# A change to a kernel

A Trainium2 kernel in Tile for eight cores. Each change is traced through the code before it is run; then its result is given, and at the end why.

## The reference

~~~python
import numpy as np
import jax
import jax.numpy as jnp
def _softmax(x, axis=-1):
    return jax.nn.softmax(x, axis=axis)
def _gelu(x):
    return jax.nn.gelu(x, approximate=True)
def _silu(x):
    return jax.nn.silu(x)
def _sigmoid(x):
    return jax.nn.sigmoid(x)
def _layernorm(x, axis=-1, eps=1e-05):
    m = jnp.mean(x, axis=axis, keepdims=True)
    v = jnp.var(x, axis=axis, keepdims=True)
    return (x - m) / jnp.sqrt(v + eps)
def _scatter_add(tgt, idx, src, axis=0):
    return tgt.at[idx].add(src)
def _segment_sum(src, seg, n):
    return jax.ops.segment_sum(src, seg, n)
kernel_name = 'mk_adaln_d1_jaxref_r8_c2e7fd'
def setup_float32(seed: int=0):
    np.random.seed(seed)
    _w = jnp.asarray
    def _L0_attn_setup():
        import jax, jax.numpy as jnp
        import numpy as np
        B, L, C = (2, 512, 128)
        H, WIN = (16, 128)
        D = C // H
        key = jax.random.key(0)
        ks = jax.random.split(key, 9)
        s = 0.02
        return {'x': jax.random.normal(ks[0], (B, L, C), jnp.float32), 'wq': jax.random.normal(ks[1], (C, C), jnp.float32) * s, 'bq': jnp.zeros((C,), jnp.float32), 'wk': jax.random.normal(ks[2], (C, C), jnp.float32) * s, 'bk': jnp.zeros((C,), jnp.float32), 'wv': jax.random.normal(ks[3], (C, C), jnp.float32) * s, 'bv': jnp.zeros((C,), jnp.float32), 'wo': jax.random.normal(ks[4], (C, C), jnp.float32) * s, 'bo': jnp.zeros((C,), jnp.float32)}
    _L0_attn_in = _L0_attn_setup()
    def _L0_ffn_setup():
        import jax, jax.numpy as jnp
        import numpy as np
        W_SCALE = 0.02
        TOP_K = 2
        key = jax.random.key(0)
        ks = jax.random.split(key, 5)
        B, S, H, I, E = (2, 128, 128, 512, 8)
        return {'x': jax.random.normal(ks[0], (B, S, H), dtype=jnp.float32), 'gate': jax.random.normal(ks[1], (H, E), dtype=jnp.float32) * W_SCALE, 'experts_w1': jax.random.normal(ks[2], (E, H, I), dtype=jnp.float32) * W_SCALE, 'experts_w2': jax.random.normal(ks[3], (E, I, H), dtype=jnp.float32) * W_SCALE, 'experts_w3': jax.random.normal(ks[4], (E, H, I), dtype=jnp.float32) * W_SCALE}
    _L0_ffn_in = _L0_ffn_setup()
    _L0_c = _w((lambda *s: np.random.randn(*s).astype(np.float32) * 0.05)(8, 128))
    _L0_wmod = _w((lambda *s: np.random.randn(*s).astype(np.float32) * 0.05)(128, 6 * 128) * 128 ** (-0.5))
    _d = {'L0_attn_x': _L0_attn_in['x'], 'L0_attn_wq': _L0_attn_in['wq'], 'L0_attn_bq': _L0_attn_in['bq'], 'L0_attn_wk': _L0_attn_in['wk'], 'L0_attn_bk': _L0_attn_in['bk'], 'L0_attn_wv': _L0_attn_in['wv'], 'L0_attn_bv': _L0_attn_in['bv'], 'L0_attn_wo': _L0_attn_in['wo'], 'L0_attn_bo': _L0_attn_in['bo'], 'L0_ffn_gate': _L0_ffn_in['gate'], 'L0_ffn_experts_w1': _L0_ffn_in['experts_w1'], 'L0_ffn_experts_w2': _L0_ffn_in['experts_w2'], 'L0_ffn_experts_w3': _L0_ffn_in['experts_w3'], 'L0_c': _L0_c, 'L0_wmod': _L0_wmod}
    _x0 = _d['L0_attn_x']
    _d['L0_attn_x'] = jax.random.normal(jax.random.fold_in(jax.random.key(0), 1), (8, 256, 128), dtype=_x0.dtype)
    del _x0
    return _d
def reference_float32(L0_attn_x, L0_attn_wq, L0_attn_bq, L0_attn_wk, L0_attn_bk, L0_attn_wv, L0_attn_bv, L0_attn_wo, L0_attn_bo, L0_ffn_gate, L0_ffn_experts_w1, L0_ffn_experts_w2, L0_ffn_experts_w3, L0_c, L0_wmod):
    def _L0_attn_ref(x, wq, bq, wk, bk, wv, bv, wo, bo):
        import jax, jax.numpy as jnp
        import numpy as np
        B, L, C = (2, 512, 128)
        H, WIN = (16, 128)
        D = C // H
        b, l, c = x.shape
        nb = l // WIN
        def heads(t):
            return t.reshape(b, l, H, D).transpose(0, 2, 1, 3)
        q = heads(x @ wq + bq)
        k = heads(x @ wk + bk)
        v = heads(x @ wv + bv)
        kp = jnp.pad(k, ((0, 0), (0, 0), (WIN, WIN), (0, 0)))
        vp = jnp.pad(v, ((0, 0), (0, 0), (WIN, WIN), (0, 0)))
        idx = np.arange(nb)[:, None] * WIN + np.arange(3 * WIN)[None, :]
        kb = kp[:, :, idx]
        vb = vp[:, :, idx]
        qb = q.reshape(b, H, nb, WIN, D)
        scores = jnp.einsum('bhnqd,bhnkd->bhnqk', qb, kb) / float(np.sqrt(D))
        r = np.arange(WIN)[:, None]
        col = np.arange(3 * WIN)[None, :]
        band = jnp.asarray(np.abs(col - r - WIN) <= WIN)
        scores = jnp.where(band, scores, -jnp.inf)
        probs = jax.nn.softmax(scores, axis=-1)
        out = jnp.einsum('bhnqk,bhnkd->bhnqd', probs, vb)
        out = out.reshape(b, H, l, D).transpose(0, 2, 1, 3).reshape(b, l, c)
        return out @ wo + bo
    def _L0_ffn_ref(x, gate, experts_w1, experts_w2, experts_w3):
        import jax, jax.numpy as jnp
        import numpy as np
        W_SCALE = 0.02
        TOP_K = 2
        E = experts_w1.shape[0]
        router_logits = jnp.einsum('bsh,he->bse', x, gate)
        routing_weights, selected = jax.lax.top_k(router_logits, TOP_K)
        routing_weights = jax.nn.softmax(routing_weights, axis=-1)
        onehot = jax.nn.one_hot(selected, E, dtype=x.dtype)
        tok_w = jnp.einsum('bsk,bske->bse', routing_weights, onehot)
        g = jnp.einsum('bsh,ehi->ebsi', x, experts_w1)
        u = jnp.einsum('bsh,ehi->ebsi', x, experts_w3)
        hid = jax.nn.silu(g) * u
        eo = jnp.einsum('ebsi,eih->ebsh', hid, experts_w2)
        out = jnp.einsum('ebsh,bse->bsh', eo, tok_w)
        return out
    x = L0_attn_x
    mod = (_silu(L0_c) @ L0_wmod).reshape(L0_c.shape[0], 6, 1, -1)
    sa, ca, ga, sb, cb, gb = (mod[:, 0], mod[:, 1], mod[:, 2], mod[:, 3], mod[:, 4], mod[:, 5])
    ga = (2 * (ga >= 0) - 1) * jnp.maximum(jnp.abs(ga), 0.25)
    gb = (2 * (gb >= 0) - 1) * jnp.maximum(jnp.abs(gb), 0.25)
    h = _layernorm(x, axis=-1) * (1 + ca) + sa
    x = x + ga * _L0_attn_ref(h, L0_attn_wq, L0_attn_bq, L0_attn_wk, L0_attn_bk, L0_attn_wv, L0_attn_bv, L0_attn_wo, L0_attn_bo)
    h = _layernorm(x, axis=-1) * (1 + cb) + sb
    x = x + gb * _L0_ffn_ref(h, L0_ffn_gate, L0_ffn_experts_w1, L0_ffn_experts_w2, L0_ffn_experts_w3)
    return x
_drawn_inputs = setup_float32
def setup_float32(seed=0):
    import zlib
    import numpy as np
    out = dict(_drawn_inputs(seed))
    spreads = {'L0_attn_bq': (0.0, 0.8),
     'L0_attn_bk': (0.0, 0.8),
     'L0_attn_bv': (0.0, 0.8),
     'L0_attn_bo': (0.0, 0.323)}
    factors = {'L0_attn_wq': 8.0,
     'L0_attn_wk': 8.0,
     'L0_attn_wv': 8.0,
     'L0_attn_wo': 8.0,
     'L0_ffn_gate': 8.0,
     'L0_ffn_experts_w1': 8.0,
     'L0_ffn_experts_w2': 8.0,
     'L0_ffn_experts_w3': 8.0}
    for name, (base, spread) in spreads.items():
        noise = np.random.default_rng([zlib.crc32(name.encode()), seed]).standard_normal(out[name].shape)
        drawn = base * np.exp(spread * noise) if base else spread * noise
        out[name] = jnp.asarray(drawn.astype(out[name].dtype))
    for name, factor in factors.items():
        out[name] = (out[name] * factor).astype(out[name].dtype)
    return out
def setup_inputs():
    return {k: jnp.asarray(v).astype(jnp.bfloat16) for k, v in setup_float32(0).items()}
def reference(**inputs):
    out = reference_float32(**{k: v.astype(jnp.float32) for k, v in inputs.items()})
    return jax.tree.map(lambda v: v.astype(jnp.bfloat16), out)
~~~

## The kernel

This version passes the check below.

~~~python
from contextlib import ExitStack
import ml_dtypes
import numpy as np
import concourse.bass as bass
import concourse.tile as tile
from concourse import mybir
from concourse.libnrt import PhysicalAddress, get_dma_mask_from_physical, logical_to_physical_core_id
dt = mybir.dt
BF, F16, F32 = dt.bfloat16, dt.float16, dt.float32
AF = mybir.ActivationFunctionType
OP = mybir.AluOpType
SAFE = 1e-30
ALL = ("core_a", "core_b", "hbm")
def input_shard_spec():
    return {"L0_attn_x": (ALL, None, None), "L0_c": (ALL, None)}
C_ID, C_MJ, C_ON, C_MM, C_LO, C_N = 0, 128, 132, 260, 516, 772
def _consts():
    t = np.zeros((128, C_N), np.float32)
    i = np.arange(128)
    t[:, C_ID:C_ID + 128] = np.eye(128)
    for j in range(4):
        t[:, C_ON + 32 * j + 8 * j:C_ON + 32 * j + 8 * j + 8] = 1.0
        t[:, C_MJ + j] = (i % 32) // 8 == j
    t[:, C_MM:C_MM + 128] = i[:, None] <= i[None, :]
    t[:, C_MM + 128:C_MM + 256] = i[:, None] >= i[None, :]
    t[:, C_LO:C_LO + 128] = i[:, None] >= i[None, :]
    t[:, C_LO + 128:C_LO + 256] = i[:, None] <= i[None, :]
    t[64:, C_MM:C_MM + 64] = t[64:, C_MM + 192:C_MM + 256]
    return t.astype(ml_dtypes.bfloat16)
def _counts():
    q = np.arange(256)
    r = np.concatenate([np.zeros(256), np.where(q < 128, 128 - q, q - 127)])
    return r[None].astype(ml_dtypes.bfloat16)
def kernel(tc: tile.TileContext, ins: dict, outs: list) -> None:
    nc = tc.nc
    V, S, G, T = nc.vector, nc.scalar, nc.gpsimd, nc.tensor
    out = outs[0]
    I = {k[3:]: v[:] for k, v in ins.items()}
    cdram = nc.inline_tensor(_consts(), name="ktable")
    sdram = nc.inline_tensor(np.repeat(np.eye(128, 4), 128, axis=1).astype(ml_dtypes.bfloat16), name="kselect")
    ndram = nc.inline_tensor(_counts(), name="kcounts")
    with ExitStack() as st:
        sb = st.enter_context(tc.tile_pool(name="sb", bufs=1))
        pp = st.enter_context(tc.tile_pool(name="pp", bufs=1, space=bass.MemoryType.PSUM))
        def t_(name, shape, d=F32):
            return sb.tile(shape, d, name=name)
        def bank(name, shape):
            return pp.tile(shape, F32, name=name, tag="bank", bufs=7)
        every = [t_("every%d" % t, [128, 8, 128], BF) for t in range(2)]
        okall = t_("okall", [128, 8, 1], BF)
        far = [nc.dram_tensor("far%d" % t, [8, 16, 1024], BF) for t in range(2)]
        cc = st.enter_context(tc.collective(replica_groups=[list(range(8))], shared_outs=[e[:] for e in every] + [okall[:]] + [f[:, :, :] for f in far], sems=5))
        st.enter_context(tc.manual_schedule())
        col = lambda a: a.rearrange("(k o) -> k o", o=1)
        row = lambda a: a.rearrange("(o k) -> o k", o=1)
        xi = t_("xi", [128, 2, 128], BF)
        nc.sync.dma_start(xi[:], I["attn_x"].rearrange("b (p t) c -> p (b t) c", t=2))
        ccol = t_("ccol", [128, 1], BF)
        nc.sync.dma_start(ccol[:], I["c"].rearrange("o k -> k o"))
        wmod = t_("wmod", [128, 768], BF)
        nc.sync.dma_start(wmod[:], I["wmod"])
        kt = t_("kt", [128, C_N], BF)
        nc.sync.dma_start(kt[:], cdram[:, :])
        wqkv = t_("wqkv", [128, 4, 128], BF)
        for i, n in enumerate(("wk", "wq", "wv")):
            nc.sync.dma_start(wqkv[:, i], I["attn_" + n])
        bcol = t_("bcol", [128, 2], BF)
        for i, n in enumerate(("bk", "bq")):
            nc.sync.dma_start(bcol[:, i:i + 1], col(I["attn_" + n]))
        bvrow = t_("bvrow", [1, 128], BF)
        nc.sync.dma_start(bvrow[:], row(I["attn_bv"]))
        cnt = t_("cnt", [1, 512], BF)
        nc.sync.dma_start(cnt[:], ndram[:, :])
        bocol = t_("bocol", [128, 1], BF)
        nc.sync.dma_start(bocol[:], col(I["attn_bo"]))
        nc.sync.dma_start(wqkv[:, 3], I["attn_wo"])
        xs = t_("xs", [128, 2, 128], BF)
        nc.sync.dma_start(xs[:], I["attn_x"].rearrange("b (t p) c -> p (b t) c", t=2))
        gate = t_("gate", [128, 8], BF)
        nc.sync.dma_start(gate[:], I["ffn_gate"])
        w1 = t_("w1", [128, 8, 512], BF)
        w3 = t_("w3", [128, 8, 512], BF)
        w2 = t_("w2", [128, 8, 4, 128], BF)
        for e in range(0, 8, 4):
            r, r2 = slice(e, e + 4), slice(4 - e, 8 - e)
            nc.sync.dma_start(w2[:, r2], I["ffn_experts_w2"][r2].rearrange("e (p q) h -> p e q h", q=4))
            nc.sync.dma_start(w1[:, r], I["ffn_experts_w1"][r].rearrange("e h i -> h e i"))
            nc.sync.dma_start(w3[:, r], I["ffn_experts_w3"][r].rearrange("e h i -> h e i"))
        sel = t_("sel", [128, 512], BF)
        nc.sync.dma_start(sel[:], sdram[:, :])
        warm = t_("warm", [128, 512], BF)
        V.memset(warm[:], 0.0)
        mhalf = t_("mhalf", [128, 2])
        V.memset(mhalf[:], -0.5)
        onesr = t_("onesr", [1, 256], BF)
        V.memset(onesr[:], 1.0)
        onesb = t_("onesb", [128, 128], BF)
        G.memset(onesb[:], 1.0)
        vm = t_("vm", [128, 2, 4 * 136], BF)
        G.memset(vm[:], 0.0)
        rwb = t_("rwb", [128, 128], BF)
        G.memset(rwb[:], 0.0)
        io = t_("io", [128, 8])
        G.iota(io[:], pattern=[[1, 8]], base=0, channel_multiplier=0, allow_small_or_imprecise_dtypes=True)
        pnd = pp.tile([128, 2, 256], F32, name="pnd", tag="nd", bufs=1)
        def dummy(n, w=256):
            for _ in range(n):
                T.matmul(pnd[:].rearrange("p a q -> p (a q)")[:, 0:w], lhsT=warm[:, 0:128], rhs=warm[:, 0:w], start=True, stop=True)
        dummy(16)
        def warm_up(n, dst, w=128):
            for _ in range(n):
                T.matmul(dst, lhsT=warm[:, 0:128], rhs=warm[:, 0:w], start=True, stop=True, skip_group_check=True)
        def stats(srcs, mv):
            s6 = t_("s6", [128, len(srcs), 6])
            for k, src in enumerate(srcs):
                V.bn_stats(s6[:, k], src)
            for k in range(len(srcs)):
                V.bn_aggr(mv[:, k], s6[:, k])
        def rsqrt(mv, n):
            rs = t_("rs", [128, n])
            V.tensor_scalar(out=rs[:], in0=mv[:, 0:n, 1], scalar1=1e-5, scalar2=None, op0=OP.add)
            G.tensor_tensor(out=rs[:], in0=rs[:], in1=mhalf[:, 0:n], op=OP.pow)
            return rs
        def normed(src, mv, k, rs):
            hn = t_("hn", [128, 128], F16)
            V.tensor_scalar(out=hn[:], in0=src, scalar1=mv[:, k, 0:1], scalar2=rs[:, k:k + 1], op0=OP.subtract, op1=OP.mult)
            return hn
        sb_tile = sb.tile
        uid = [0]
        def t_(name, shape, d=F32):
            uid[0] += 1
            return sb_tile(shape, d, name="%s_%d" % (name, uid[0]))
        mv1 = t_("mv1", [128, 2, 2])
        stats([xi[:, t] for t in range(2)], mv1)
        rs1 = rsqrt(mv1, 2)
        th = t_("th", [128, 1])
        S.activation(th[:], ccol[:], AF.Tanh, scale=0.5)
        scf = t_("scf", [128, 1])
        c2 = t_("c2", [128, 1])
        V.tensor_scalar(out=c2[:], in0=ccol[:], scalar1=0.5, scalar2=None, op0=OP.mult)
        V.scalar_tensor_tensor(out=scf[:], in0=th[:], scalar=1.0, in1=c2[:], op0=OP.add, op1=OP.mult)
        sch = t_("sch", [128, 2], BF)
        V.tensor_copy(out=sch[:, 0:1], in_=scf[:])
        V.tensor_tensor(out=sch[:, 1:2], in0=scf[:], in1=sch[:, 0:1], op=OP.subtract)
        pm = bank("pm", [128, 6])
        for i in range(6):
            for s in range(2):
                T.matmul(pm[:, i:i + 1], lhsT=wmod[:, 128 * i:128 * i + 128], rhs=sch[:, s:s + 1], start=s == 0, stop=s == 1)
        hn1 = [normed(xi[:, t], mv1, t, rs1) for t in range(2)]
        mod = t_("mod", [128, 6])
        V.tensor_copy(out=mod[:], in_=pm[:])
        V.tensor_scalar(out=mod[:, 1::3], in0=mod[:, 1::3], scalar1=1.0, scalar2=None, op0=OP.add)
        idf = t_("idf", [128, 128])
        S.copy(idf[:], kt[:, C_ID:C_ID + 128])
        mj = t_("mj", [128, 4])
        S.mul(mj[:], kt[:, C_MJ:C_MJ + 4], float(1.0 / np.sqrt(8.0)))
        bqk = t_("bqk", [128, 2])
        S.copy(bqk[:], bcol[:])
        hT = t_("hT", [128, 256], F16)
        kT = t_("kT", [128, 256], F16)
        qm = t_("qm", [128, 4, 256], F16)
        pts = [bank("pt", [128, 128]) for t in range(2)]
        for t in range(2):
            T.matmul(pts[t][:], lhsT=hn1[t][:], rhs=kt[:, C_ID:C_ID + 128], start=True, stop=True)
        hTv = hT[:].rearrange("c (p t) -> c t p", t=2)
        V.tensor_scalar(out=hTv[:, 0], in0=pts[0][:], scalar1=mod[:, 1:2], scalar2=mod[:, 0:1], op0=OP.mult, op1=OP.add)
        S.activation(hTv[:, 1], pts[1][:], AF.Identity, scale=mod[:, 1:2], bias=mod[:, 0:1])
        dummy(2, 512)
        pqs, pks = [None, None], [None, None]
        def proj_in(i, t):
            p = bank("pi", [128, 128])
            T.matmul(p[:], lhsT=wqkv[:, i], rhs=hT[:, 128 * t:128 * t + 128], start=True, stop=True)
            (pks, pqs)[i][t] = p
        def kcopy(t):
            S.activation(kT[:, 128 * t:128 * t + 128], pks[t][:], AF.Identity, bias=bqk[:, 0:1])
        def qmask(t, lo, hi):
            n = hi - lo
            V.scalar_tensor_tensor(out=qm[:, :, 128 * t + lo:128 * t + hi],
                                   in0=pqs[t][:, lo:hi].rearrange("c (o q) -> c o q", o=1).to_broadcast([128, 4, n]),
                                   scalar=bqk[:, 1:2], in1=mj[:].rearrange("c (j o) -> c j o", o=1).to_broadcast([128, 4, n]),
                                   op0=OP.add, op1=OP.mult)
        gc = t_("gc", [128, 3])
        sg2 = t_("sg2", [128, 2])
        ga2 = mod[:, 2::3]
        V.tensor_scalar(out=sg2[:], in0=ga2, scalar1=0.0, scalar2=2.0, op0=OP.is_ge, op1=OP.mult)
        V.tensor_scalar(out=sg2[:], in0=sg2[:], scalar1=1.0, scalar2=None, op0=OP.subtract)
        V.tensor_tensor(out=gc[:, 0:2], in0=ga2, in1=sg2[:], op=OP.mult)
        V.scalar_tensor_tensor(out=gc[:, 0:2], in0=gc[:, 0:2], scalar=0.25, in1=sg2[:], op0=OP.max, op1=OP.mult)
        proj_in(0, 0)
        kcopy(0)
        proj_in(1, 0)
        qmask(0, 64, 128)
        proj_in(0, 1)
        kcopy(1)
        proj_in(1, 1)
        dummy(2, 512)
        qmask(0, 0, 64)
        qmask(1, 0, 128)
        gs = t_("gs", [128, 2, 3], BF)
        dg = t_("dg", [128, 6, 128], BF)
        G.tensor_tensor(out=gc[:, 2:3], in0=gc[:, 0:1], in1=bocol[:], op=OP.mult)
        G.tensor_copy(out=gs[:, 0], in_=gc[:])
        G.tensor_tensor(out=gs[:, 1], in0=gc[:], in1=gs[:, 0], op=OP.subtract)
        def diag(lo, hi):
            V.tensor_tensor(out=dg[:, lo:hi], in0=kt[:, C_ID:C_ID + 128].rearrange("p (o c) -> p o c", o=1).to_broadcast([128, hi - lo, 128]),
                            in1=gs[:].rearrange("p a (b o) -> p (a b) o", o=1)[:, lo:hi].to_broadcast([128, hi - lo, 128]), op=OP.mult)
        ex = t_("ex", [128, 4, 4, 2, 4, 64], BF)
        rden = t_("rden", [128, 256])
        aT = t_("aT", [128, 256], F16)
        QR = [slice(64 * w, 64 * w + 64) for w in range(4)]
        def score(w, dummies=0):
            qb = w // 2
            if w == 3:
                tl = [bank("ps", [128, 4, 64]) for _ in range(4)]
                for g in range(4):
                    pr = slice(32 * g, 32 * g + 32)
                    T.matmul(tl[g][:], lhsT=kT[pr, 128:256], rhs=qm[pr, :, QR[3]], start=True, stop=True, skip_group_check=True)
                return tl
            tl = [bank("ps", [128, 2, 4, 64]) for g in range(4)]
            warm_up(dummies, tl[0][:].rearrange("p a j q -> p (a j q)"), 512)
            for g in range(4):
                pr = slice(32 * g, 32 * g + 32)
                T.matmul(tl[g][:, 0], lhsT=kT[pr, 128 * qb:128 * qb + 128], rhs=qm[pr, :, QR[w]], start=True, stop=True,
                         skip_group_check=True)
            for g in range(4):
                pr = slice(32 * g, 32 * g + 32)
                if w == 0:
                    T.matmul(tl[g][0:64, 1], lhsT=kT[pr, 128:192], rhs=qm[pr, :, QR[0]], start=True, stop=True, skip_group_check=True,
                             tile_position=(32 * g, 0))
                    T.matmul(tl[g][64:128, 1], lhsT=kT[pr, 64:128], rhs=qm[pr, :, QR[3]], start=True, stop=True, skip_group_check=True,
                             tile_position=(32 * g, 64))
                else:
                    kb = 1 - qb
                    T.matmul(tl[g][:, 1], lhsT=kT[pr, 128 * kb:128 * kb + 128], rhs=qm[pr, :, QR[w]], start=True, stop=True,
                             skip_group_check=True)
            return tl
        def exps(w, tl):
            if w == 3:
                for g in range(4):
                    S.activation(ex[:, 3, g, 0], tl[g][:], AF.Exp)
                return
            for g in range(4):
                S.activation(ex[:, w, g], tl[g][:], AF.Exp)
        def mask(w, gs=slice(0, 4)):
            e = ex[:, w, gs, 1]
            V.tensor_tensor(out=e, in0=e, in1=kt[:, C_MM + 64 * w:C_MM + 64 * w + 64].rearrange("p (a b q) -> p a b q", a=1, b=1)
                            .to_broadcast([128, gs.stop - gs.start, 4, 64]), op=OP.mult)
        def av(qs, sl, kp, kb, qw, stop):
            n = len(qs)
            r = slice(64 * qs[0], 64 * qs[0] + 64 * n)
            for j in range(4):
                for k in range(2):
                    for g in range(4):
                        lh = vm[kp, kb, 128 * j + 32 * g:128 * j + 32 * g + 32] if k == 0 else kt[kp, C_ON + 32 * j:C_ON + 32 * j + 32]
                        T.matmul(pnd[32 * g:32 * g + 32, k, r], lhsT=lh, rhs=ex[kp, qw:qw + n, g, sl, j], start=False,
                                 stop=stop and j == 3, skip_group_check=True, tile_position=(kp.start, 32 * g))
        KA, KL, KH = slice(0, 128), slice(0, 64), slice(64, 128)
        def norm_a(lo, hi):
            r = slice(lo, hi)
            V.reciprocal(rden[:, r], pnd[:, 1, r])
            V.tensor_tensor(out=aT[:, r], in0=pnd[:, 0, r], in1=rden[:, r], op=OP.mult)
        def value():
            pv = pnd[:, 0].rearrange("p (b c) -> p b c", b=2)
            for kb in range(2):
                T.matmul(pv[:, kb], lhsT=hT[:, 128 * kb:128 * kb + 128], rhs=wqkv[:, 2], start=True, stop=False)
                T.matmul(pv[:, kb], lhsT=onesr[:, 0:128], rhs=bvrow[:], start=False, stop=True)
            for kb in range(2):
                V.tensor_copy(
                    out=vm[:, kb].rearrange("p (j x) -> p j x", x=136)[:, :, 0:128].rearrange("p j (g y) -> p j g y", y=32)[:, :, :, 0:8],
                    in_=pv[:, kb].rearrange("p (g j d) -> p j g d", g=4, j=4))
        tl1 = score(1)
        exps(1, tl1)
        diag(0, 6)
        value()
        tl0 = score(0)
        exps(0, tl0)
        mask(1)
        pg = bank("pg", [128, 384])
        warm_up(1, pg[:], 384)
        for i in range(2):
            T.matmul(pg[:], lhsT=onesb[:], rhs=dg[:, 3 * i:3 * i + 3].rearrange("p a c -> p (a c)"), start=i == 0, stop=i == 1)
        T.matmul(pnd[:].rearrange("p a q -> p (a q)"), lhsT=onesr[:, 0:128], rhs=cnt[:], start=True, stop=False, skip_group_check=True)
        av([1], 1, KA, 1, 1, False)
        av([1], 0, KA, 0, 1, True)
        tl2 = score(2)
        exps(2, tl2)
        gg = t_("gg", [128, 3, 128])
        V.tensor_copy(out=gg[:].rearrange("p a c -> p (a c)"), in_=pg[:])
        gbb = t_("gbb", [128, 128], BF)
        G.tensor_copy(out=gbb[:], in_=gg[:, 1])
        wog = t_("wog", [128, 128], F16)
        G.tensor_tensor(out=wog[:], in0=wqkv[:, 3], in1=gg[:, 0], op=OP.mult)
        xb = t_("xb", [128, 2, 128])
        G.tensor_tensor(out=xb[:, 0], in0=xs[:, 0], in1=gg[:, 2], op=OP.add)
        G.tensor_tensor(out=xb[:, 1], in0=xs[:, 1], in1=gg[:, 2], op=OP.add)
        gatef = t_("gatef", [128, 8])
        G.tensor_copy(out=gatef[:], in_=gate[:])
        w2g = t_("w2g", [128, 4, 4, 128], BF)
        def scale_w2(e, h):
            r = slice(2 * h, 2 * h + 2)
            G.tensor_tensor(out=w2g[:, e - 4, r], in0=w2[:, e, r],
                            in1=gbb[:].rearrange("p (o c) -> p o c", o=1).to_broadcast([128, 2, 128]), op=OP.mult)
        for h in range(4):
            scale_w2(4 + h // 2, h % 2)
        h2b = [t_("h2b", [128, 128], BF) for t in range(2)]
        h2f = [t_("h2f", [128, 128]) for t in range(2)]
        x2 = [t_("x2", [128, 128]) for t in range(2)]
        rwt = [t_("rwt", [128, 8]) for t in range(2)]
        def proj(t):
            py = bank("py", [128, 512])
            if t == 0:
                warm_up(1, py[:], 512)
            T.matmul(py[:, 0:128], lhsT=aT[:, 128 * t:128 * t + 128], rhs=wog[:], start=True, stop=True)
            return py[:, 0:128]
        def resid_steps(t, py, into):
            V.tensor_tensor(out=x2[t][:], in0=py, in1=xb[:, t], op=OP.add)
            yield
            s6 = t_("s6", [128, 6])
            V.bn_stats(s6[:], x2[t][:])
            yield
            mv = t_("mv", [128, 1, 2])
            V.bn_aggr(mv[:, 0], s6[:])
            yield
            into.extend([mv, rsqrt(mv, 1)])
        def resid(t, py):
            into = []
            for _ in resid_steps(t, py, into):
                pass
            return into
        def norm2(t, mv, rs):
            hn = t_("hn", [128, 128])
            V.tensor_scalar(out=hn[:], in0=x2[t][:], scalar1=mv[:, 0, 0:1], scalar2=rs[:, 0:1], op0=OP.subtract, op1=OP.mult)
            return hn
        def h2_steps(t, hn):
            pt = bank("pt", [128, 512])
            if t == 0:
                warm_up(1, pt[:], 512)
            T.transpose(pt[:, 0:128], hn[:], idf[:])
            yield
            if t == 0:
                S.activation(h2b[t][:], pt[:, 0:128], AF.Identity, scale=mod[:, 4:5], bias=mod[:, 3:4])
            V.tensor_scalar(out=h2f[t][:], in0=pt[:, 0:128], scalar1=mod[:, 4:5], scalar2=mod[:, 3:4], op0=OP.mult, op1=OP.add)
            yield
            if t == 1:
                V.tensor_copy(out=h2b[t][:], in_=h2f[t][:])
        def h2(t, hn):
            for _ in h2_steps(t, hn):
                pass
        def route_steps(t, into):
            pl = bank("pl", [128, 8])
            mx, mi = t_("mx", [128, 8]), t_("mi", [128, 8], dt.uint32)
            dm, mif = t_("dm", [128, 1]), t_("mif", [128, 2])
            pick, sm, df = t_("pick", [128, 2, 8]), t_("sm", [128, 8]), t_("df", [128, 8])
            T.matmul(pl[:], lhsT=h2f[t][:], rhs=gatef[:], start=True, stop=True)
            yield
            V.max(mx[:], pl[:])
            yield
            V.max_index(mi[:], mx[:], pl[:])
            G.tensor_copy(out=mif[:], in_=mi[:, 0:2])
            for i in range(2):
                G.tensor_scalar(out=pick[:, i], in0=io[:], scalar1=mif[:, i:i + 1], scalar2=0.5, op0=OP.is_equal, op1=OP.mult)
            G.tensor_tensor(out=sm[:], in0=pick[:, 0], in1=pick[:, 1], op=OP.add)
            G.tensor_tensor(out=df[:], in0=pick[:, 1], in1=pick[:, 0], op=OP.subtract)
            yield
            V.tensor_tensor(out=dm[:], in0=mx[:, 1:2], in1=mx[:, 0:1], op=OP.subtract)
            into.extend([dm, sm, df])
        def route(t):
            into = []
            for _ in route_steps(t, into):
                pass
            return into
        def squash(dm, sm, df):
            S.activation(dm[:], dm[:], AF.Tanh, scale=0.5)
        def weigh(t, dm, sm, df):
            V.scalar_tensor_tensor(out=rwt[t][:], in0=df[:], scalar=dm[:], in1=sm[:], op0=OP.mult, op1=OP.add)
        res = [t_("res", [128, 128], BF) for t in range(2)]
        hid = {}
        h2r = t_("h2r", [128, 4, 128], BF)
        def rows_b(dm, sm, df):
            V.scalar_tensor_tensor(out=rwb[:, 0:4], in0=df[:, 4:8], scalar=dm[:], in1=sm[:, 4:8], op0=OP.mult, op1=OP.add)
        def rows_t():
            rwr = t_("rwr", [128, 128], BF)
            p = bank("prt", [128, 128])
            T.matmul(p[:], lhsT=rwb[:], rhs=kt[:, C_ID:C_ID + 128], start=True, stop=True)
            S.copy(rwr[:], p[:])
            return rwr
        def rows_pe(rwr):
            p = bank("prw", [128, 4, 128])
            for e in range(4):
                T.matmul(p[:, e], lhsT=sel[:, 128 * e:128 * e + 128], rhs=rwr[:], start=True, stop=True)
            return p
        def rows(p):
            V.tensor_tensor(out=h2r[:], in0=p[:], in1=h2f[1][:].rearrange("p (o c) -> p o c", o=1).to_broadcast([128, 4, 128]), op=OP.mult)
        def up_pe(t, e):
            ps = [bank("pu", [128, 4, 128]) for _ in range(2)]
            for p, w in zip(ps, (w1, w3)):
                for q in range(4):
                    T.matmul(p[:, q], lhsT=w[:, e].rearrange("h (p q) -> h q p", q=4)[:, q],
                             rhs=h2r[:, e - 4] if w is w3 and t == 1 and e >= 4 else h2b[t][:], start=True, stop=True)
            return ps
        sgs = {}
        def halves(t, e):
            return [slice(0, 2), slice(2, 4)] if t == 1 and e >= 6 else [slice(0, 4)]
        def silu(t, e, ps):
            sgs[t, e] = sb.tile([128, 4, 128], BF, name="sg", tag="sg", bufs=3)
            for r in halves(t, e):
                S.activation(sgs[t, e][:, r], ps[0][:, r], AF.Silu)
        def mult(t, e, ps):
            h = sb.tile([128, 4, 128], BF, name="hid", tag="hid", bufs=6)
            for r in halves(t, e):
                V.tensor_tensor(out=h[:, r], in0=sgs[t, e][:, r], in1=ps[1][:, r], op=OP.mult)
            hid[t, e] = h
        acc = [t_("acc", [128, 128]) for t in range(2)]
        last = {}
        def down_pe(t, e):
            if t == 1 and e >= 4:
                if e == 4:
                    last["po"] = bank("po", [128, 128])
                po = last["po"]
                for q in range(4):
                    T.matmul(po[:], lhsT=hid[t, e][:, q], rhs=w2g[:, e - 4, q], start=e == 4 and q == 0, stop=e == 7 and q == 3,
                             skip_group_check=True)
                return po
            po = bank("po", [128, 128]) if e % 2 == 0 else pp.tile([128, 128], F32, name="po", tag="nd", bufs=1)
            for q in range(4):
                T.matmul(po[:], lhsT=hid[t, e][:, q], rhs=w2[:, e, q], start=q == 0, stop=q == 3)
            return po
        def down_add(t, e, po):
            rw = rwt[t][:, e:e + 1]
            if t == 1 and e >= 4:
                if e == 7:
                    V.tensor_tensor(out=res[t][:], in0=po[:], in1=x2[t][:], op=OP.add)
                return
            if e == 0:
                S.activation(acc[t][:], po[:], AF.Copy, scale=rw)
                return
            eo = sb.tile([128, 128], F32, name="eo", tag="eo", bufs=3)
            S.activation(eo[:], po[:], AF.Copy, scale=rw)
            if t == 1 and e == 3:
                G.tensor_tensor(out=eo[:], in0=eo[:], in1=gg[:, 1], op=OP.mult)
                G.tensor_tensor(out=x2[t][:], in0=eo[:], in1=x2[t][:], op=OP.add)
                return
            G.tensor_tensor(out=acc[t][:], in0=eo[:], in1=acc[t][:], op=OP.add)
            if t == 1 and e == 2:
                total(1)
        def down(t, e):
            down_add(t, e, down_pe(t, e))
        def total(t):
            G.tensor_tensor(out=acc[t][:], in0=acc[t][:], in1=gg[:, 1], op=OP.mult)
            G.tensor_tensor(out=(res if t == 0 else x2)[t][:], in0=acc[t][:], in1=x2[t][:], op=OP.add)
        mask(0, slice(0, 2))
        norm_a(64, 128)
        mask(0, slice(2, 4))
        av([0], 0, KA, 0, 0, False)
        av([0], 1, KL, 1, 0, True)
        tl3 = score(3)
        exps(3, tl3)
        norm_a(0, 64)
        py0 = proj(0)
        tb = t_("tb", [1, 1])
        S.activation(tb[:], ex[0:1, 3, 3, 0, 3, 63:64], AF.Silu)
        mask(2, slice(0, 2))
        mask(2, slice(2, 4))
        st0 = resid(0, py0)
        av([2], 1, KA, 0, 2, False)
        av([3], 1, KH, 0, 0, False)
        av([2, 3], 0, KA, 1, 2, True)
        hn0 = norm2(0, *st0)
        norm_a(128, 256)
        h2(0, hn0)
        okt = t_("okt", [128, 256], BF)
        G.tensor_scalar(out=okt[:], in0=rden[:], scalar1=SAFE, scalar2=None, op0=OP.is_ge)
        for h in range(4, 6):
            scale_w2(4 + h // 2, h % 2)
        seq = [(t, e) for t in range(2) for e in range(8)]
        incs = []
        ups = {}
        def ship(t):
            for arm in tc.SwitchCoreId([mybir.EngineType.Pool, mybir.EngineType.SP], n=256):
                rank = arm.logical % 8
                to = [logical_to_physical_core_id(arm.logical - rank + r, arm.node_id_4, trn_type="TRN2") for r in range(8)]
                pa = PhysicalAddress.from_phys(to[0], node_id=arm.node_id_4)
                cc.remote_dma(far[t][rank, :, :], res[t][:], remote_sem=cc.sems[t], pid=pa.pnc, routing_id=pa.rid,
                              dma_engine_mask=get_dma_mask_from_physical(to[rank], to[0]))
                if rank == 0:
                    cc.wait_inc(cc.sems[t], sum(bin(get_dma_mask_from_physical(c, to[0])).count("1") for c in to), acquire=[far[t][:, :, :]])
                    nc.sync.dma_start(out[:, 128 * t:128 * t + 128].rearrange("b (i j) h -> i b (j h)", i=16),
                                      far[t][:, :, :].rearrange("r i x -> i r x"))
        go = lambda it: next(it, None)
        r0, r1, st1 = [], [], []
        pos = {}
        before = {n: [n - 3] for n in range(3, 12)}
        after = {12: [9], 13: [10, 11], 15: [12]}
        adds = {n: before.get(n, []) + after.get(n, []) for n in range(16)}
        for n, (t, e) in enumerate(seq):
            for m in before.get(n, ()):
                pos[m] = down_pe(*seq[m])
            u = up_pe(t, e)
            silu(t, e, u)
            if n == 10:
                prw = rows_pe(rwr)
            if n == 5:
                h21 = h2_steps(1, hn1)
                go(h21)
            for m in after.get(n, ()):
                pos[m] = down_pe(*seq[m])
            if n == 0:
                u0 = u
                route0 = route_steps(0, r0)
                go(route0)
            elif n == 1:
                resid1 = resid_steps(1, proj(1), st1)
                go(route0)
                mult(*seq[0], u0)
                go(route0)
                go(route0)
                go(resid1)
                mult(t, e, u)
                go(resid1)
                go(resid1)
                go(resid1)
                for h in range(6, 8):
                    scale_w2(4 + h // 2, h % 2)
            elif n == 2:
                squash(*r0)
                weigh(0, *r0)
                mult(t, e, u)
                hn1 = norm2(1, *st1)
            elif n == 5:
                go(h21)
                mult(t, e, u)
            elif n == 6:
                route1 = route_steps(1, r1)
                go(route1)
                go(route1)
                go(h21)
                go(route1)
                go(route1)
                mult(t, e, u)
            elif n == 7:
                squash(*r1)
                mult(t, e, u)
            elif n == 8:
                rows_b(*r1)
                weigh(1, *r1)
                mult(t, e, u)
            elif n == 10:
                rows(prw)
                mult(t, e, u)
            else:
                mult(t, e, u)
            if n == 9:
                rwr = rows_t()
            for m in adds[n]:
                down_add(*seq[m], pos[m])
            if n == 5:
                pf = bank("pf", [128, 1])
                for i in range(2):
                    T.matmul(pf[:], lhsT=okt[:, 128 * i:128 * i + 128], rhs=onesb[:, 0:1], start=i == 0, stop=i == 1)
                okc = t_("okc", [128, 1], BF)
                S.activation(okc[:], pf[:], AF.Copy)
            if n == 6:
                incs.append(cc.remote_dma_broadcast_einops(okall[:], okc[:], remote_sem=cc.sems[2], repeat="R p f -> S p R f"))
            if n == 10:
                total(0)
                ship(0)
        down(*seq[13])
        cc.wait_inc(cc.sems[2], incs[0], acquire=[okall[:]])
        pt = bank("ptot", [128, 8])
        T.matmul(pt[:], lhsT=onesb[:], rhs=okall[:].rearrange("p r f -> p (r f)"), start=True, stop=True)
        oks, tot = t_("oks", [1, 8]), t_("tot", [1, 1])
        S.activation(oks[:], pt[0:1, :], AF.Copy, accum_out=tot[:])
        bad = t_("bad", [1, 1], dt.int32)
        S.activation(bad[:], tot[:], AF.Copy, scale=-1.0, bias=float(8 * 128 * 256))
        down(*seq[14])
        down(*seq[15])
        ship(1)
        redo = nc.values_load(bad[0:1, 0:1], min_val=0, max_val=8 * 128 * 256)
        with tc.If(redo != 0):
            big = t_("big", [128, 2, 256])
            V.memset(big[:], 0.0)
            V.tensor_scalar(out=big[:, 0, 128:256], in0=kt[:, C_LO:C_LO + 128], scalar1=-1.0, scalar2=1e38, op0=OP.add, op1=OP.mult)
            V.tensor_scalar(out=big[:, 1, 0:128], in0=kt[:, C_LO + 128:C_LO + 256], scalar1=-1.0, scalar2=1e38, op0=OP.add, op1=OP.mult)
            idb = kt[:, C_ID:C_ID + 128]
            npad = t_("npad", [128, 2])
            pn = bank("pn", [128, 2])
            for b in range(2):
                T.matmul(pn[:, b:b + 1], lhsT=cnt[0:1, 256 + 128 * b:384 + 128 * b], rhs=onesr[0:1, 0:1], start=True, stop=True)
            V.tensor_copy(out=npad[:], in_=pn[:])
            for b in range(2):
                at = t_("at", [128, 128])
                for h in range(0, 16, 2):
                    g, j = divmod(h, 4)
                    pr = slice(32 * g, 32 * g + 32)
                    sc = bank("sc", [128, 2, 256])
                    for i in range(2):
                        T.matmul(sc[:, i], lhsT=qm[pr, j + i, 128 * b:128 * b + 128], rhs=kT[pr, :], start=True, stop=True)
                    ss = sb.tile([128, 2, 256], F32, name="ss", tag="ss", bufs=2)
                    V.tensor_tensor(out=ss[:], in0=sc[:], in1=big[:, b:b + 1].to_broadcast([128, 2, 256]), op=OP.add)
                    st4 = sb.tile([128, 4, 2], F32, name="st4", tag="st4", bufs=2)
                    V.tensor_reduce(out=st4[:, 0], in_=ss[:], op=OP.max, axis=mybir.AxisListType.X)
                    V.tensor_scalar(out=st4[:, 0], in0=st4[:, 0], scalar1=0.0, scalar2=-1.0, op0=OP.max, op1=OP.mult)
                    pb = sb.tile([128, 2, 256], BF, name="pb", tag="pb", bufs=2)
                    for i in range(2):
                        S.activation(pb[:, i], ss[:, i], AF.Exp, bias=st4[:, 0, i:i + 1], accum_out=st4[:, 1, i:i + 1])
                    S.activation(st4[:, 2], st4[:, 0], AF.Exp)
                    V.scalar_tensor_tensor(out=st4[:, 3], in0=st4[:, 2], scalar=npad[:, b:b + 1], in1=st4[:, 1], op0=OP.mult, op1=OP.add)
                    V.reciprocal(st4[:, 3], st4[:, 3])
                    tp = bank("tp", [128, 4, 128])
                    for i in range(4):
                        T.matmul(tp[:, i], lhsT=pb[:].rearrange("p i (k c) -> p (i k) c", k=2)[:, i], rhs=idb, start=True, stop=True)
                    pT = sb.tile([128, 4, 128], BF, name="pT", tag="pT", bufs=2)
                    V.tensor_copy(out=pT[:], in_=tp[:])
                    ov = bank("ov", [128, 2, 8])
                    for i in range(4):
                        c = 136 * (j + i // 2) + 32 * g
                        T.matmul(ov[:, i // 2], lhsT=pT[:, i], rhs=vm[:, i % 2, c:c + 8], start=i % 2 == 0, stop=i % 2 == 1)
                    V.tensor_tensor(out=at[:, 8 * h:8 * h + 16].rearrange("p (i d) -> p i d", i=2), in0=ov[:],
                                    in1=st4[:, 3].rearrange("p (i o) -> p i o", o=1).to_broadcast([128, 2, 8]), op=OP.mult)
                ta = bank("ta", [128, 128])
                T.transpose(ta[:], at[:], idf[:])
                V.tensor_copy(out=aT[:, 128 * b:128 * b + 128], in_=ta[:])
            h2w = t_("h2w", [128, 2, 128], BF)
            for t in range(2):
                hn = norm2(t, *resid(t, proj(t)))
                h2(t, hn)
                G.tensor_copy(out=h2w[:, t], in_=h2b[t][:])
                r = route(t)
                squash(*r)
                weigh(t, *r)
            rows_b(*r)
            rows(rows_pe(rows_t()))
            h2s = t_("h2s", [128, 4, 2, 128], BF)
            for e in range(4):
                G.tensor_copy(out=h2s[:, e, 0], in_=h2w[:, 0])
                G.tensor_copy(out=h2s[:, e, 1], in_=h2r[:, e])
            for e in range(8):
                sg = sb.tile([128, 4, 256], BF, name="sgw", tag="sgw", bufs=2)
                hw = sb.tile([128, 4, 256], BF, name="hidw", tag="hidw", bufs=2)
                for k in range(2):
                    ps = [bank("pw", [128, 2, 256]) for _ in range(2)]
                    for p, w in zip(ps, (w1, w3)):
                        for q in range(2):
                            T.matmul(p[:, q], lhsT=w[:, e].rearrange("h (p q) -> h q p", q=4)[:, 2 * k + q],
                                     rhs=(h2s[:, e - 4] if w is w3 and e >= 4 else h2w[:]).rearrange("p t c -> p (t c)"),
                                     start=True, stop=True)
                    S.activation(sg[:, 2 * k:2 * k + 2], ps[0][:], AF.Silu)
                    V.tensor_tensor(out=hw[:, 2 * k:2 * k + 2], in0=sg[:, 2 * k:2 * k + 2], in1=ps[1][:], op=OP.mult)
                for t in range(2):
                    hid[t, e] = hw[:, :, 128 * t:128 * t + 128]
                    down(t, e)
            total(0)
            incs = [cc.remote_dma_broadcast_einops(every[t][:], res[t][:], remote_sem=cc.sems[t + 3], repeat="R p f -> S p R f")
                    for t in range(2)]
            for t in range(2):
                cc.wait_inc(cc.sems[t + 3], incs[t], acquire=[every[t][:]])
                nc.sync.dma_start(out[:, 128 * t:128 * t + 128].rearrange("b p h -> p b h"), every[t][:])
~~~

## The check

Each version is built for the chip and then run in the instruction-level simulator with its race detector on. The run must end, and the outputs must be finite and agree with the reference within bounds. A version can fail by a data race, a semaphore race, a deadlock, NaN or inf, wrong values, a read of memory that it has not written, or a refusal by the build. The simulator fills memory that was never written with NaN and refuses most reads of bytes that still belong to an earlier tile. Tile gives a tile its slot at its first write; tiles of one tag take their slots in the order in which the code first writes them, while other ready work may be reordered; a deadlock over slots is found when the kernel is built.

## Change 1, to the kernel above

~~~diff
--- before.py
+++ after.py
@@ -26,6 +26,7 @@
     t[:, C_LO:C_LO + 128] = i[:, None] >= i[None, :]
     t[:, C_LO + 128:C_LO + 256] = i[:, None] <= i[None, :]
     t[64:, C_MM:C_MM + 64] = t[64:, C_MM + 192:C_MM + 256]
+    t[:, C_MM:C_MM + 256] = (t[:, C_MM:C_MM + 256] - 1.0) * 1e38
     return t.astype(ml_dtypes.bfloat16)
 def _counts():
     q = np.arange(256)
@@ -219,19 +220,23 @@
             tl = [bank("ps", [128, 2, 4, 64]) for g in range(4)]
             warm_up(dummies, tl[0][:].rearrange("p a j q -> p (a j q)"), 512)
             for g in range(4):
+                T.matmul(tl[g][:, 1], lhsT=kt[:, C_ID:C_ID + 128],
+                         rhs=kt[:, C_MM + 64 * w:C_MM + 64 * w + 64].rearrange("p (o q) -> p o q", o=1).to_broadcast([128, 4, 64]),
+                         start=True, stop=False, skip_group_check=True)
+            for g in range(4):
                 pr = slice(32 * g, 32 * g + 32)
                 T.matmul(tl[g][:, 0], lhsT=kT[pr, 128 * qb:128 * qb + 128], rhs=qm[pr, :, QR[w]], start=True, stop=True,
                          skip_group_check=True)
             for g in range(4):
                 pr = slice(32 * g, 32 * g + 32)
                 if w == 0:
-                    T.matmul(tl[g][0:64, 1], lhsT=kT[pr, 128:192], rhs=qm[pr, :, QR[0]], start=True, stop=True, skip_group_check=True,
+                    T.matmul(tl[g][0:64, 1], lhsT=kT[pr, 128:192], rhs=qm[pr, :, QR[0]], start=False, stop=True, skip_group_check=True,
                              tile_position=(32 * g, 0))
-                    T.matmul(tl[g][64:128, 1], lhsT=kT[pr, 64:128], rhs=qm[pr, :, QR[3]], start=True, stop=True, skip_group_check=True,
+                    T.matmul(tl[g][64:128, 1], lhsT=kT[pr, 64:128], rhs=qm[pr, :, QR[3]], start=False, stop=True, skip_group_check=True,
                              tile_position=(32 * g, 64))
                 else:
                     kb = 1 - qb
-                    T.matmul(tl[g][:, 1], lhsT=kT[pr, 128 * kb:128 * kb + 128], rhs=qm[pr, :, QR[w]], start=True, stop=True,
+                    T.matmul(tl[g][:, 1], lhsT=kT[pr, 128 * kb:128 * kb + 128], rhs=qm[pr, :, QR[w]], start=False, stop=True,
                              skip_group_check=True)
             return tl
         def exps(w, tl):
@@ -241,10 +246,6 @@
                 return
             for g in range(4):
                 S.activation(ex[:, w, g], tl[g][:], AF.Exp)
-        def mask(w, gs=slice(0, 4)):
-            e = ex[:, w, gs, 1]
-            V.tensor_tensor(out=e, in0=e, in1=kt[:, C_MM + 64 * w:C_MM + 64 * w + 64].rearrange("p (a b q) -> p a b q", a=1, b=1)
-                            .to_broadcast([128, gs.stop - gs.start, 4, 64]), op=OP.mult)
         def av(qs, sl, kp, kb, qw, stop):
             n = len(qs)
             r = slice(64 * qs[0], 64 * qs[0] + 64 * n)
@@ -270,11 +271,10 @@
                     in_=pv[:, kb].rearrange("p (g j d) -> p j g d", g=4, j=4))
         tl1 = score(1)
         exps(1, tl1)
+        value()
         diag(0, 6)
-        value()
         tl0 = score(0)
         exps(0, tl0)
-        mask(1)
         pg = bank("pg", [128, 384])
         warm_up(1, pg[:], 384)
         for i in range(2):
@@ -448,9 +448,7 @@
         def total(t):
             G.tensor_tensor(out=acc[t][:], in0=acc[t][:], in1=gg[:, 1], op=OP.mult)
             G.tensor_tensor(out=(res if t == 0 else x2)[t][:], in0=acc[t][:], in1=x2[t][:], op=OP.add)
-        mask(0, slice(0, 2))
         norm_a(64, 128)
-        mask(0, slice(2, 4))
         av([0], 0, KA, 0, 0, False)
         av([0], 1, KL, 1, 0, True)
         tl3 = score(3)
@@ -459,8 +457,6 @@
         py0 = proj(0)
         tb = t_("tb", [1, 1])
         S.activation(tb[:], ex[0:1, 3, 3, 0, 3, 63:64], AF.Silu)
-        mask(2, slice(0, 2))
-        mask(2, slice(2, 4))
         st0 = resid(0, py0)
         av([2], 1, KA, 0, 2, False)
         av([3], 1, KH, 0, 0, False)
~~~

### Trace

1. The diff, hunk by hunk.
   - `_consts`: columns 260 to 515 of `kt` change from 0/1 to `(m - 1) * 1e38`, that is 0 or -1e38, in bf16.
   - `score(w)`, w = 0, 1, 2: four added matmuls, identity times mask, into `tl[g][:, 1]` with `start=True, stop=False`. The later key matmuls into `tl[g][:, 1]` go from `start=True` to `start=False`.
   - `mask` and its five calls, DVE products over `ex[:, w, gs, 1]`, are deleted.
   - `value()` and `diag(0, 6)` change places.
   - No tag, semaphore or tile shape changes.

2. Table values. Are they finite and correctly placed? The new line runs after `t[64:, C_MM:C_MM + 64] = ...`, so the window-3 triangle in rows 64 to 127 of window 0 is converted as well. 1e38 lies below the bf16 maximum of about 3.4e38. The other readers of the table use `C_ID`, `C_MJ`, `C_ON` and `C_LO` (from 516), all outside 260 to 515. `C_LO` keeps its 0/1 form for the `big` computation. Nothing is wrong here.

3. Operands of the added matmul. `lhsT=kt[:, 0:128]` is [128, 128] bf16. `rhs` is [128, 64] broadcast to [128, 4, 64], so N = 256. The output `tl[g][:, 1]` is [128, 4, 64] fp32, 1 KiB of a 2 KiB bank. Output element (k, j, q) is the sum over p of I[p, k] * m[p, q], which is m[k, q]: 0 or -1e38, since 0 times -1e38 is zero. `kt` is filled by its DMA before this point, and Tile tracks that read. The operands are legal and the value produced is the intended bias.

4. Does that bias survive until the key matmul adds to it? `tl[g]` is `[128, 2, 4, 64]` fp32: 512 words, exactly one bank per g. `[:, 0]` is words 0 to 255 and `[:, 1]` is words 256 to 511 of the same bank. Running `score(1)` by hand, with qb = 0 and kb = 1:
   - The mask loop, g = 0 to 3, starts each bank: bits of words 256 to 511 are set in all four quadrants, data = bias.
   - The next loop, g = 0: `T.matmul(tl[g][:, 0], lhsT=kT[pr, 0:128], ..., start=True, stop=True, skip_group_check=True)`, with an output of 128 partitions. The Trainium skill's page "PSUM — Partial Sum Buffer" states that a matmul with `first_mm` clears the written bits of the whole 2 KiB bank on every quadrant it writes, whichever bytes it names, and leaves the data alone. So the bits of words 256 to 511 are cleared in bank 0, while the bias bytes stay. Trips g = 1, 2 and 3 do the same to their own banks.
   - The last loop: `T.matmul(tl[g][:, 1], lhsT=kT[pr, 128:256], ..., start=False, stop=True)`. The same page says that a matmul without `first_mm` overwrites where the bit is clear. The raw scores therefore replace the bias in words 256 to 511.

   The result is unmasked scores, with no error raised; `skip_group_check=True` is on all three matmuls.

5. Could the order differ so that the clear comes first? All twelve matmuls are on TensorE, in code order inside `tc.manual_schedule()`. The TensorE page of the Trainium skill says that matmuls start and complete in program order. Mask, then `[:, 0]`, then `[:, 1]` is what executes.

6. Window 2: qb = 1, kb = 0, the same three loops and the same loss. Window 0: two key matmuls per g, partitions 0 to 63 and 64 to 127, both `start=False`. The `[:, 0]` matmul covers all four quadrants, so bits are clear in both halves. The first overwrites quadrants 0 and 1, the second overwrites quadrants 2 and 3. The mask is lost in all three windows, and with it the window-3 triangle held in window 0.

7. What do the wrong scores do? `exps` now gives `ex[:, w, g, 1]` = exp(raw score), which the old version also computed before multiplying by 0 or 1. Thus no new overflow arises: the same exponentials existed on the passing path. The deleted `mask` calls were the only zeroing, and no later line zeroes them. `av([1], 1, KA, 1, 1, False)` and its siblings then add out-of-band keys into numerator and denominator. For query 64, keys 193 to 255 should be excluded and are counted; for query 0, keys 129 to 191. With projection weights scaled by 8, scores spread by several units, so those keys carry real weight. The gate `ga` is at least 0.25 in magnitude, so the error reaches `x2` and the router.

8. Does the fallback rescue it? `okt` tests `rden >= SAFE`. Extra positive terms make the denominator somewhat larger, still far from 1e30, so `bad` stays 0 and the recomputation under `tc.If(redo != 0)` is not taken. The faulty result ships.

9. Removed waits. The `mask` calls sat on DVE between `exps` and `av`. `av` reads `ex` as the activations write it, and that read-after-write remains tracked on the tile. No other wait went with them.

10. `value()` before `diag`. `value` reads `hT`, `wqkv[:, 2]`, `onesr` and `bvrow`, all written earlier; it writes `pnd[:, 0]` and `vm`. `diag` reads `kt` and `gs` and writes `dg`, first read by the `pg` matmuls further down. The two are independent, and the later `cnt` matmul still starts the `pnd` bank after `value` has finished with it.

11. Row tiles and slots. The full-height mask matmul and the 32-row score matmul of group g share a bank, but they are in different tiling modes (128 rows against 32), and the 32-row matmuls of one bank all use row group g. The tag sequence of `bank` is unaltered, as no tile is added. No deadlock or race appears here.

12. Weighing. The one fault is certain on every schedule: `start=True` on `tl[g][:, 0]` clears the bits of the bias in the same bank, so `start=False` on `tl[g][:, 1]` overwrites instead of adding. Values stay finite. The forecast is that the kernel builds and runs to the end, with outputs outside the bounds because the band mask is missing.

Verdict before the run: it gives wrong values (chance of passing: 3 in 100).

### Result

The version gave wrong values.

~~~text
AssertionError: relative error 3.060605e-01 > 2e-2
assert 0.30606047107001116 < 0.02
~~~

## Trying a fix

Step 4, extended by step 6, found it: `start=True` on `tl[g][:, 0]` clears the bias's bits, so the 0.306 relative error against 2e-2 is the missing band mask. The bias must start the bank last before its key matmul; `tl[g][:, 0]` needs no bits afterwards.

~~~diff
--- before.py
+++ after.py
@@ -221,11 +221,11 @@
             warm_up(dummies, tl[0][:].rearrange("p a j q -> p (a j q)"), 512)
             for g in range(4):
+                pr = slice(32 * g, 32 * g + 32)
+                T.matmul(tl[g][:, 0], lhsT=kT[pr, 128 * qb:128 * qb + 128], rhs=qm[pr, :, QR[w]], start=True, stop=True,
+                         skip_group_check=True)
+            for g in range(4):
                 T.matmul(tl[g][:, 1], lhsT=kt[:, C_ID:C_ID + 128],
                          rhs=kt[:, C_MM + 64 * w:C_MM + 64 * w + 64].rearrange("p (o q) -> p o q", o=1).to_broadcast([128, 4, 64]),
                          start=True, stop=False, skip_group_check=True)
-            for g in range(4):
-                pr = slice(32 * g, 32 * g + 32)
-                T.matmul(tl[g][:, 0], lhsT=kT[pr, 128 * qb:128 * qb + 128], rhs=qm[pr, :, QR[w]], start=True, stop=True,
-                         skip_group_check=True)
             for g in range(4):
                 pr = slice(32 * g, 32 * g + 32)
~~~

Now the last `start=True` in each bank is the bias matmul, which sets the bits of `tl[g][:, 1]` in all four quadrants; the key matmuls, both halves of window 0 included, add to it. Clearing bits leaves the finished data of `tl[g][:, 0]` intact. Scores near -1e38 exponentiate to 0. No tile or slot order changes. The small risk is a hidden fault in the full-height matmul between row tiles of one bank. Chance of passing: 92 in 100.

The patched version passed the check.

The pass confirms that the bias survives once its matmul follows `tl[g][:, 0]`; the patched version was not run on a chip. The patch cures the fault by reordering two loops, adds no wait and keeps the whole change. "The bias must start the bank last" is too strong: with the old order, `start=False` on `tl[g][:, 0]` would also leave the bias's bits set, and would overwrite words whose bits are clear.

## Why change 1 failed

The rule that decides the case is from the Trainium skill's page "PSUM — Partial Sum Buffer": a matmul with `first_mm` clears the written bits of the whole bank on each quadrant that it writes, and leaves the data untouched. Before the change both halves used `start=True`, but each was written by complete groups with nothing accumulated later, so the clear took nothing that was still needed. A chip would be harmed as well: the page measured this bank-wide clear on trn2, with no error raised (this kernel on a chip: not run).

The trace in hindsight. The forecast of wrong values was right. Step 4 decided it, by walking the three loops over one bank and applying the bank-wide clear; step 6 carried it to windows 0 and 2. Steps 7 and 8 partly estimate: the weight of the extra keys, and the fallback not being taken. The measured error bears out that weight. No second fault was named, and the pass of the patched version showed none behind the first.

To carry over. When a bias is preloaded into part of a PSUM bank for later accumulation, check every matmul between the preload and the add for a start flag on that bank and quadrant, even on disjoint columns.
